# Causal ALiBi attention layer followed by a routed expert feed-forward

A Trainium2 kernel in raw Bass, and a series of changes to it. Each change is traced through the code, then its result is given.

The kernel splits values into high and low float16 parts and projects keys, queries, values and router logits on the tensor engine. It then walks 8 batches of 4 head groups: the tensor engine makes scores, the scalar engine exponentiates them, Pool masks them, and the weighted sums pass through `ysb`, `invert`, `normalise` and `pack` into `yp` for the output projection. During these loops the vector engine routes tokens to experts, and Pool scatters their rows into `xs_d`. The last phase runs 39 tiles through `up`, `gelu`, `low`, `down` and `combine`, with hidden slots rotating by 3 and row slots by 8. Each engine follows its own instruction stream, and counting semaphores such as `h_made`, `hl_made` and `y_normal` order them.

## The inputs

The reference program's inputs, by name, type and shape:

~~~text
L0_attn_x: float32 [8, 512, 256]
L0_attn_W_kqv: float32 [256, 768]
L0_attn_b_kqv: float32 [768]
L0_attn_W_proj: float32 [256, 256]
L0_attn_b_proj: float32 [256]
L0_attn_slopes: float32 [16]
L0_ffn_Wg: float32 [256, 8]
L0_ffn_W1: float32 [8, 256, 512]
L0_ffn_W2: float32 [8, 512, 256]
~~~

## The kernel

This version passes the check below. Parts that the changes do not touch are left out, as marked.

~~~python
from contextlib import ExitStack
import concourse.bass as bass
from concourse import mybir
F32, F16, BF16 = mybir.dt.float32, mybir.dt.float16, mybir.dt.bfloat16
I32, U32 = mybir.dt.int32, mybir.dt.uint32
ALU = mybir.AluOpType
ACT = mybir.ActivationFunctionType
AX = mybir.AxisListType.X
P = 128
B, S, E, H, D = 8, 512, 256, 16, 16
T = B * S
NT = T // P
TB = S // P
EC = E // P
X, FF = 8, 512
FC = FF // P
CAP = T // X
SLOTS = 8
AHEAD = 4
OUT_BANKS = (4, 5, 0, 1)
HID_BANKS = (2, 3, 6)
HID = len(HID_BANKS)
ROWS_FIRST = 3
TILES = NT + X
WORK = TILES - 1
HG = 4
NG = H // HG
NP = H // 2
WS = 256.0
WQ = 16.0
SCORE = 1.0 / (4.0 * WQ * WQ)
POS = 32.0
SHIFT = 32768.0
NEG = -1e30 / SCORE
FAR_Q = -60000.0
EPS = 1e-5
HALF = 64
R_DATA = 3
BLOCKS = 3
ROWS = BLOCKS * D
R_SHIFT = R_DATA + ROWS
R_FREE = R_SHIFT + 2
QROWS = ROWS + 2
FARS = HALF - R_FREE
FAR = -(-S // (2 * FARS + 1))
MID = 256
VW = D + 1
ROW = 2 * E + 4
BITS = 30
ROUTED = 4
SCATTERS = ((5, 4), (6, 4))
HALVES = 3
NO_TOKEN = 1 << 20
UNITS = [((0, 3),), ((1, 3),), ((0, 2), (0, 0)), ((1, 2), (1, 0)), ((0, 1), (1, 1))]
NU = len(UNITS)
PIECES = [(0, (0,)), (1, (0,)), (0, (1, 3)), (1, (1, 3)), (None, (2,))]
PARTS = [(c, j) for c in range(2) for j in range(len(PIECES))]
NSJ = len(PARTS)
SLOTS_ROW = NSJ * NG
LEAD = 10
STEPS = [(0, u) for u in (1, 8, 15, 22, 29, 36)] + [(n, u) for n in range(1, ROUTED) for u in (2, 8, 14)]
at_slot = lambda n, u: (n + u // SLOTS_ROW, u % SLOTS_ROW // NSJ, u % NSJ)
COUNT_AT = {at_slot(n, u): it for it, (n, u) in enumerate(STEPS)}
TOTAL_AT = {at_slot(n, u + 5): it for it, (n, u) in enumerate(STEPS)}
TAKE_AT = {at_slot(n, u + 6): it for it, (n, u) in enumerate(STEPS)}
assert 2 * len(STEPS) == BITS
UNITS_BY = lambda n, u: min((n * SLOTS_ROW + u + LEAD) // 2, NU * NG * (B - 1))
UNITS_AT = lambda n, u: range(UNITS_BY(n, u) if n + u else 0, UNITS_BY(n, u + 1))
TURN = SLOTS_ROW - LEAD + 1
PROJECT = {(2, 7): 0, (2, 9): 1, (3, 4): 2, (3, 7): 3}
RESIDUAL = {(2, 8): 0, (3, 0): 1, (3, 5): 2, (3, 8): 3}
W_AT = (0, 512, 1024, 896)
W_ALL = 1280
PIECES_AT = {3: (0,), 6: (1, 2, 3)}
NQ = 4
def layer(nc, x, w_kqv, b_kqv, w_proj, b_proj, slopes, wg, w1, w2, out):
    x_t = x.rearrange("b (t p) e -> b p t e", p=P)
    qk_d = [nc.dram_tensor(f"{n}_parts", [B, 2, r, NP * S], F16, kind="Internal").ap() for n, r in (("k", ROWS), ("q", QROWS))]
    xa_d = nc.dram_tensor("x_plus_attention", [T, E], F32, kind="Internal").ap()
    ws_d = nc.dram_tensor("expert_parts", [X, P, 2, 2, 1024], F16, kind="Internal").ap()
    xs_d = nc.dram_tensor("sorted_rows", [TILES * P, ROW], F16, kind="Internal").ap()
# ... lines 82 to 84 left out
    with ExitStack() as ctx:
        def sb(name, shape, dt):
            return ctx.enter_context(nc.sbuf_tensor(name, shape, dt))
        def sem(name):
            return ctx.enter_context(nc.semaphore(name))
        def sems(name, n=2):
            return [sem(f"{name}{i}") for i in range(n)]
        ps = ctx.enter_context(nc.psum_tensor("ps", [P, 8, 512], F32))
# ... lines 93 to 155 left out
        K_POS, K_ONES = slice(0, 3), slice(32, 34)
        K_FAR, Q_FAR = slice(64, 64 + 2 * FARS), slice(96, 96 + 2 * FARS)
        wk_f = yn_all[:, :, :].rearrange("p a b -> p (a b)")[:, 0:EC * (3 * E + X)].rearrange("p (k c) -> p k c", k=EC)
        flat = pr_all[:, :, :].rearrange("p a b -> p (a b)")
        at = [0]
        def cut(n_bytes, dt, pattern=None, **dims):
            n = n_bytes // 4
            v = flat[:, at[0]:at[0] + n]
            at[0] += n
            assert at[0] <= 8 * W_ALL
            v = v if dt == F32 else v.bitcast(dt)
            return v.rearrange(pattern, **dims) if pattern else v
# ... lines 168 to 214 left out
        s_made, exp_made, sel_made = sem("s_made"), sem("exp_made"), sem("sel_made")
        y_zero, y_made, y_copied, y_normal = sem("y_zero"), sem("y_made"), sem("y_copied"), sem("y_normal")
        pj_made, xadd_made = sem("pj_made"), sem("xadd_made")
        cnt_made, tot_made = sem("cnt_made"), sem("tot_made")
        rt_dve, rt_pe = sem("rt_dve"), sem("rt_pe")
        pos_made, scattered, list_init, w1_in, w2_in = sem("pos_made"), sem("scattered"), sem("list_init"), sem("w1_in"), sem("w2_in")
        xs_in, xT_in, h_made, hg_made, hh_made, hl_made, o_made, ob_made = (
            sems("xs_in", SLOTS), sems("xT_in", SLOTS), sem("h_made"), sem("hg_made"), sem("hh_made"),
            sem("hl_made"), sem("o_made"), sem("ob_made"))
        xg_in, ob_out = sems("xg_in", SLOTS), sems("ob_out", SLOTS)
        rec_made = sem("rec_made")
        consts = sem("consts")
        apart = sem("apart")
        zrows_in, bias_made, xb_made = sem("zrows_in"), sem("bias_made"), sem("xb_made")
        yp_in, xr_made = sems("yp_in", NG), sem("xr_made")
        zeros, marks_read, tot_read = sem("zeros"), sem("marks_read"), sem("tot_read")
        prt_made, thr_made = sem("prt_made"), sem("thr_made")
        block = ctx.enter_context(nc.Block())
        def after(eng, signal, value):
            if not isinstance(value, int) or value > 0:
                eng.wait_ge(signal, value)
        def wait_apart(eng, signal, value):
            eng.wait_ge(signal, value)
            eng.sem_inc(apart, 1)
        def halves(st, rows):
            return [st[HALF * e + rows.start:HALF * e + rows.stop] for e in range(2)]
        @block.sync
        def _(sp):
            sp.dma_start(xin[0], x_t[0]).then_inc(x_in[0], 16)
            sp.dma_start(wk_f[:, :, 0:3 * E], w_kqv.rearrange("(k p) c -> p k c", p=P)).then_inc(w_in, 16)
            sp.dma_start(wk_f[:, :, 3 * E:], wg.rearrange("(k p) c -> p k c", p=P)).then_inc(w_in, 16)
            for c in range(4):
                sp.dma_start(bqk[:, c:c + 1], b_kqv[c * P:(c + 1) * P].rearrange("(h d) -> d h", d=D),
                             allow_slow_non_contiguous=True).then_inc(w_in, 16)
            sp.dma_start(sl[0:3, 0, :], slopes.partition_broadcast(3)).then_inc(sl_in, 16)
            sp.dma_start(wp[:, :, :], w_proj.rearrange("(i p) n -> p i n", p=P)).then_inc(cst_in, 16)
            sp.dma_start(bv[:, :], b_kqv[2 * E:3 * E].rearrange("(i p) -> p i", p=P),
                         allow_slow_non_contiguous=True).then_inc(cst_in, 16)
            sp.dma_start(xb[:, :], b_proj.partition_broadcast(P)).then_inc(cst_in, 16)
            def constant_rows():
                sp.wait_ge(consts, 1)
                sp.wait_ge(zeros, 4)
                def constants(dst, src):
                    n = dst.shape[0]
                    sp.dma_start(dst, c_rows[src][:, None, :].broadcast_to([n, dst.shape[1], S])).then_inc(rows_in[0], 16)
                for e in range(2):
                    r0 = HALF * e
# ... lines 262 to 267 left out
            def alibi_rows():
                sp.wait_ge(al_made, 2)
                for p in range(2):
                    sp.dma_start(qs[HALF:HALF + 3, p, 1], qs[0:3, 1, 0]).then_inc(rows_in[1], 16)
                sp.wait_ge(rows_in[1], 32)
                sp.dma_start(qs[0:3, 1, 0], qs[0:3, 0, 0]).then_inc(rows_in[2], 16)
            def load_group(n, g):
                p, cs = n % 2, slice(2 * g, 2 * g + 2)
                for e in range(2):
                    for dst, src in ((ks[HALF * e + R_DATA:HALF * e + R_SHIFT, p, cs], qk_d[0]),
                                     (qs[HALF * e + R_DATA:HALF * e + R_FREE, p, e, cs], qk_d[1])):
                        v = src[n, g // 2].rearrange("r (c e n) -> r e c n", e=2, n=S)
                        sp.dma_start(dst, v[:, e, 2 * (g % 2):2 * (g % 2) + 2, :]).then_inc(grp_in[p][g], 16)
            def store_parts(n, c):
                sp.wait_ge(lo_made, 4 * n + c + 1)
                both, again = ((0, 2), (1, 0))[c // 2]
                v = qk_d[c // 2][n, c % 2, :, :]
                sp.dma_start(v[both * D:(both + 2) * D].rearrange("(s d) (h n) -> (d h) s n", s=2, n=S),
                             pt[n % 2][c]).then_inc(parts_out[n % 2][c], 16)
                sp.dma_start(v[again * D:(again + 1) * D].rearrange("d (h n) -> (d h) n", n=S),
                             pt[n % 2][c][:, 0, :]).then_inc(parts_out[n % 2][c], 16)
            def load_x(n):
                sp.dma_start(xr[:, :, :], x_t[n]).then_inc(xr_in, 16)
            for n in range(B):
                if n == 1:
                    sp.wait_ge(const_made, 11)
                    sp.dma_start(qk_d[1][:, :, ROWS:QROWS, :].rearrange("b a r m -> (b a) (r m)"),
                                 empty[0:2 * B, 0:S][:, None, :].broadcast_to([2 * B, 2 * NP, S])).then_inc(zrows_in, 16)
                if n == 2:
                    constant_rows()
# ... lines 298 to 321 left out
            def store_quarter(q):
                x_, a_, j = q // NQ, q % NQ // 2, q % 2
                sp.wait_ge(we_lo, q + 1)
                for part in range(2):
                    sp.dma_start(ws_d[x_, :, part, a_, j * 512:(j + 1) * 512], wq_part[j][part]).then_inc(we_out[j], 16)
            def shift_rows(n):
                sp.wait_ge(c_made, n + 1)
                for e in range(2):
                    for r in range(2):
                        row = HALF * e + R_SHIFT + r
                        sp.dma_start(qs[row:row + 1, n % 2, e].rearrange("p c (t q) -> p (c t) q", q=P),
                                     cc[NP * TB * e:NP * TB * (e + 1), r, :]).then_inc(c_in[n % 2], 16)
            def pack(G):
                half, r0 = G // 2, HALF * (G % 2)
                sp.wait_ge(y_normal, G + 1)
                if half >= HALVES:
                    sp.wait_ge(pj_made, TB * ((half - HALVES) // 2 + 1))
                for j in range(HG):
                    sp.dma_start(yp[r0 + D * j:r0 + D * (j + 1), half % HALVES, :], yn[32 * j:32 * j + D, G % 2, :]
                                 ).then_inc(yp_in[G % NG], 16)
            def store_sum(n):
                sp.wait_ge(xadd_made, TB * (n + 1))
                sp.dma_start(xa_t[n], xr[:, :, :]).then_inc(xa_out, 16)
# ... lines 345 to 351 left out
            for n in range(B):
                for g in range(NG):
# ... lines 354 to 358 left out
                    if n == B - 1 and g == 0:
# ... lines 360 to 362 left out
                        for a_ in range(2):
                            sp.dma_start(w1_sb[:, :, a_, :], ws_d[:, :, a_, 0, :].rearrange("x p w -> p x w")).then_inc(w1_in, 16)
                    if n == B - 1 and g == 2:
                        sp.wait_ge(s_made, NSJ * NG * (B - 1))
# ... lines 367 to 376 left out
                    if n < B - 2:
                        sp.wait_ge(s_made, NSJ * (NG * n + g + 1))
                        load_group(n + 2, g)
                    if NG * n + g >= 2 and g != 2 and (n, g) != (B - 1, NG - 1):
                        pack(NG * n + g - 2)
            def load_rows(s, q):
                sp.dma_start_transpose(out=xT[:, q], in_=xs_d[s * P:(s + 1) * P, 0:2 * E]).then_inc(xT_in[q], 16)
            def load_tokens(s, q):
                sp.dma_start(token[:, q, :], xs_words[s * P:(s + 1) * P, E:E + 2]).then_inc(xs_in[q], 16)
            sp.wait_ge(y_made, NG * B - 1)
            strips = {1: NG * B - 3, 2: NG * B - 2, 3: NG * B - 1}
            for q in range(SLOTS):
                load_rows(q, q)
                if q in strips:
                    pack(strips[q])
                if q % 2:
                    load_tokens(q - 1, q - 1)
                    load_tokens(q, q)
            store_sum(B - 1)
            for s in range(SLOTS, SLOTS + ROWS_FIRST):
                sp.wait_ge(h_made, s - SLOTS + 1)
                load_rows(s, s % SLOTS)
            for k in range(1, WORK // SLOTS):
                for q in range(SLOTS):
                    s = k * SLOTS + q
                    sp.wait_ge(h_made, s + ROWS_FIRST - SLOTS + 1)
                    load_rows(s + ROWS_FIRST, (q + ROWS_FIRST) % SLOTS)
                    sp.wait_ge(ob_out[q], k * 16)
                    load_tokens(s, q)
            for s in range(WORK // SLOTS * SLOTS, WORK):
                if s + ROWS_FIRST < WORK:
                    sp.wait_ge(h_made, s + ROWS_FIRST - SLOTS + 1)
                    load_rows(s + ROWS_FIRST, (s + ROWS_FIRST) % SLOTS)
                sp.wait_ge(ob_out[s % SLOTS], 16 * (WORK // SLOTS))
                load_tokens(s, s % SLOTS)
            for q in range(SLOTS):
                sp.wait_ge(ob_out[q], 16 * (WORK // SLOTS + (q < WORK % SLOTS)))
        @block.gpsimd
        def _(pool):
            step = [0]
            def mark(ins):
                step[0] += 1
                ins.then_inc(pool_step, 1)
                pool.wait_ge(pool_step, step[0])
# ... lines 421 to 428 left out
            def halves_of_rows(n):
                pool.wait_ge(xn_made, n + 1)
                v = xnp[:, n * TB:(n + 1) * TB, :]
                mark(pool.tensor_copy(v[:, :, 0:E], xn))
                pool.tensor_tensor(v[:, :, E:2 * E], xn, v[:, :, 0:E], ALU.subtract).then_inc(xw_made, 1)
# ... lines 434 to 475 left out
            def ints(pattern, n, b0, out_ap, chan=0):
                mark(pool.iota(iot[:, 0:n], pattern=pattern, base=b0, channel_multiplier=chan))
                mark(pool.tensor_copy(out_ap, iot[:, 0:n]))
# ... lines 479 to 496 left out
            def expert_low(q):
                j = q % 2
                pool.wait_ge(we_hi, q + 1)
                pool.tensor_tensor(wq_part[j][1], wq[j], wq_part[j][0], ALU.subtract).then_inc(we_lo, 1)
            def normalise(G):
                pool.wait_ge(rec_made, G + 1)
                if G >= 2:
                    pool.wait_ge(yp_in[(G - 2) % NG], 16 * HG * ((G - 2) // NG + 1))
                pool.tensor_tensor(yn[:, G % 2, :], ysb[:, G % 2, :], rec_wide[:, :], ALU.mult).then_inc(y_normal, 1)
            def add_bias(n):
                pool.wait_ge(xr_in, 16 * (n + 1))
                pool.tensor_tensor(xr[:, :, :], xr[:, :, :], xb[:, None, :].broadcast_to([P, TB, E]), ALU.add).then_inc(xr_made, 1)
            def scatter(t):
                pool.indirect_dma_start(out=xs_words, out_offset=bass.IndirectOffsetOnAxis(ap=pos[:, t:t + 1].bitcast(U32), axis=0),
                                        in_=xnp[:, t, :].bitcast(I32), in_offset=None).then_inc(scattered, 16)
            pool.wait_ge(bias_made, 1)
            for q in range(NQ):
                expert_low(q)
            pool.dma_start(xs_words.rearrange("(s p) c -> p s c", p=P),
                           empty[:, :].bitcast(I32)[:, None, :].broadcast_to([P, TILES, ROW // 2])).then_inc(list_init, 16)
            sent = 0
            for n in range(B):
# ... lines 519 to 521 left out
                for g in range(NG):
                    G = NG * n + g
                    for c in range(2):
                        pool.wait_ge(exp_made, NSJ * G + (c + 1) * len(PIECES))
                        h0 = HG * (g % 2) + 2 * c
                        for h in (h0, h0 + 1):
                            c0 = h * W_ALL if h < 7 else h * W_ALL + P - S
                            v = flat[:, c0:c0 + 3 * S].rearrange("p (t q) -> p t q", q=S)
                            v = v[:, :, 0:P] if h < 7 else v[:, :, S - P:S]
                            pool.affine_select(out=v, in_=v, compare_op=ALU.is_ge, fill=0.0, base=0,
                                               pattern=[[0, 3], [1, P]], channel_multiplier=-1).then_inc(sel_made, 1)
                        v = pr_all[:, h0:h0 + 2, W_AT[3]:W_AT[3] + P]
                        pool.affine_select(out=v, in_=v, compare_op=ALU.is_ge, fill=0.0, base=0,
                                           pattern=[[0, 2], [1, P]], channel_multiplier=-1).then_inc(sel_made, 1)
                        if c == 0 and n < X - 1:
                            expert_low(NQ * (n + 1) + g)
                    if G >= 2:
                        normalise(G - 2)
                    if n == 0 and g == 1:
                        pool.wait_ge(xb_made, 1)
                        add_bias(0)
                    elif n > 1 and g == 0:
                        add_bias(n - 1)
                    for row, each in SCATTERS:
                        for _ in range(each if row == n else 0):
                            scatter(sent)
                            sent += 1
            assert sent == NT
            normalise(NG * B - 2)
            add_bias(B - 1)
            normalise(NG * B - 1)
            def tile_c(s, k, q):
                wait_apart(pool, xs_in[q], 16 * (k + 1))
                pool.indirect_dma_start(out=xg[:, q, :], out_offset=None, in_=xa_d,
                                        in_offset=bass.IndirectOffsetOnAxis(ap=token[:, q, 0:1].bitcast(U32), axis=0),
                                        bounds_check=T - 1, oob_is_err=False).then_inc(xg_in[q], 16)
            def scatter_c(s, k, q):
                wait_apart(pool, ob_made, s + 1)
                pool.indirect_dma_start(out=out_rows, out_offset=bass.IndirectOffsetOnAxis(ap=token[:, q, 0:1].bitcast(U32), axis=0),
                                        in_=ob[:, q, :], in_offset=None,
                                        bounds_check=T - 1, oob_is_err=False).then_inc(ob_out[q], 16)
            pool.wait_ge(y_made, NG * B)
            mark(pool.memset(xg[:, :, :], 0.0))
            pool.wait_ge(xa_out, 16 * B)
# ... lines 566 to 579 left out
        def _(act):
            def root(n):
                act.wait_ge(stats, n + 1)
                act.activation(std[:, :], mv[:, :, 1], ACT.Sqrt, bias=epst[:, 0:1]).then_inc(std_made, 1)
            def take_rows(n):
                act.wait_ge(t_made, n + 1)
                after(act, v_made, 4 * (n - 1))
                for a_ in range(1 if n else 2):
                    act.activation(xt[n % 2][:, a_].rearrange("p k n -> p (k n)"), bank[a_].bitcast(F16),
                                   ACT.Copy).then_inc(t_used, 1)
            for n in (1, 2):
                act.dma_start(xin[n], x_t[n]).then_inc(x_in[n], 16)
# ... lines 592 to 596 left out
            for k in range(EC):
                act.activation(w_h[:, k, 0:2 * E].rearrange("p (c d h) -> p c d h", d=D, h=8),
                               wk_f[:, k, 0:2 * E].rearrange("p (c h d) -> p c d h", d=D, h=8),
                               ACT.Copy, scale=WQ).then_inc(w_split, 1)
            act.activation(w_h[:, :, 2 * E:], wk_f[:, :, 2 * E:], ACT.Copy, scale=WS).then_inc(w_split, 1)
            act.activation(bqk[:, :], bqk[:, :], ACT.Copy, scale=WQ).then_inc(act_step, 1)
            act.wait_ge(act_step, 2)
            take_rows(0)
            root(1)
            for n in range(B):
                def hi(c):
                    act.wait_ge(qk_made, 4 * n + c + 1)
                    after(act, parts_out[n % 2][c], 32 * (n // 2))
                    act.activation(pt[n % 2][c][:, 0, :], bank[2 + c], ACT.Identity, bias=bqk[:, c:c + 1]).then_inc(hi_made, 1)
# ... lines 611 to 619 left out
                for t in range(TB):
                    act.wait_ge(v_made, 4 * n + t + 1)
                    vb = bank[6 + t % 2]
                    act.activation(vt[:, n, t, :, 0:D], vb[:, 0:E].rearrange("p (h d) -> p h d", h=H), ACT.Copy, scale=1.0 / WS)
                    act.activation(lg[:, 4 * n + t, :], vb[:, E:E + X], ACT.Copy, scale=1.0 / WS).then_inc(v_used, 1)
            act.wait_ge(lg_made, 1)
            act.activation(pe8[:, :, :], lg[:, :, :], ACT.Exp).then_inc(exp8, 1)
            def expert_high(q):
                j = q % 2
                act.wait_ge(we_in[j], 16 * (q // 2 + 1))
                after(act, we_out[j], 32 * (q // 2))
                act.activation(wq_part[j][0], wq[j], ACT.Copy, scale=WS)
                act.activation(wq[j], wq[j], ACT.Copy, scale=WS).then_inc(we_hi, 1)
            def copy_y(G):
                act.wait_ge(y_made, G + 1)
                after(act, y_normal, G - 1)
                act.activation(ysb[:, G % 2, :], bank[6], ACT.Copy).then_inc(y_copied, 1)
            for q in range(NQ):
                expert_high(q)
            for n in range(B):
                for g in range(NG):
                    G = NG * n + g
                    after(act, y_made, G - 1)
                    for k, (c, j) in enumerate(PARTS):
                        v = NSJ * G + k
                        h0, (e, ts) = HG * (g % 2) + 2 * c, PIECES[j]
                        src, c0 = bank[4 + v % 2], W_AT[ts[0]]
                        if e is None:
                            src, dst = src.rearrange("p (e n) -> p e n", e=2), pr_all[:, h0:h0 + 2, c0:c0 + S // 2]
                        else:
                            dst = pr_all[:, h0 + e, c0:c0 + S]
                        act.wait_ge(s_made, v + 1)
                        act.activation(dst, src, ACT.Exp, scale=SCORE).then_inc(exp_made, 1)
                        if k == 8 and G >= 1:
                            copy_y(G - 1)
                        if k == 5 and n < X - 1:
                            expert_high(NQ * (n + 1) + g)
            copy_y(NG * B - 1)
            def gelu(s):
                q = s % HID
                act.wait_ge(h_made, s + 1)
                after(act, hl_made, s - HID + 1)
                act.activation(hg[:, q, :], bank[HID_BANKS[q]], ACT.Gelu, scale=1.0 / WS).then_inc(hg_made, 1)
                act.wait_ge(hg_made, s + 1)
                after(act, o_made, s - HID + 1)
                act.activation(hh[:, q, 0, :], hg[:, q, :], ACT.Copy).then_inc(hh_made, 1)
            for s in range(WORK):
                gelu(s)
        @block.vector
        def _(dve):
            step = [0]
            def mark(ins):
                step[0] += 1
                ins.then_inc(dve_step, 1)
                dve.wait_ge(dve_step, step[0])
            def measure(n):
                dve.wait_ge(x_in[n % 3], 16 * (n // 3 + 1))
                for t in range(TB):
                    last = dve.bn_stats(bst[:, t, :], xin[n % 3][:, t, :])
                mark(last)
                after(dve, std_made, n)
                for t in range(TB):
                    last = dve.bn_aggr(mv[:, t, :], bst[:, t, :])
# ... lines 683 to 720 left out
            for n in range(B):
# ... lines 722 to 725 left out
                for c in range(4):
                    dve.wait_ge(hi_made, 4 * n + c + 1)
                    dve.scalar_tensor_tensor(out=pt[n % 2][c][:, 1, :], in0=bank[2 + c], scalar=bqk[:, c:c + 1],
                                             in1=pt[n % 2][c][:, 0, :], op0=ALU.add, op1=ALU.subtract).then_inc(lo_made, 1)
                if n < B - 1:
                    dve.wait_ge(t_made, n + 2)
# ... lines 732 to 742 left out
            dve.wait_ge(bias_made, 1)
            dve.tensor_tensor(xb[:, :], bank[7][:, 0:E], xb[:, :], ALU.add).then_inc(xb_made, 1)
            def row_max(n1, g, k):
                u = NU * (NG * n1 + g) + k
# ... lines 747 to 752 left out
                for c, t in UNITS[k][:0 if k == NU - 1 else None]:
                    w = P * (t + 1)
                    last = dve.tensor_reduce(mx[:, n1 % 2, :, 2 * g + c, t], ps[:, 2 * (u % 2):2 * (u % 2) + 2, c0:c0 + w],
                                             AX, ALU.max)
                    c0 += w
                last.then_inc(max_made, 1)
            def make_shift(n1):
                dve.wait_ge(ct_made, n1 + 1)
                if n1 >= 1:
                    dve.wait_ge(c_in[(n1 - 1) % 2], 64 * ((n1 - 1) // 2 + 1))
                v = bank[7][0:HALF, 256:256 + P]
                mark(dve.tensor_scalar(cc[:, 0, :], v, -1.0 / SHIFT, None, ALU.mult))
                dve.scalar_tensor_tensor(out=cc[:, 1, :], in0=v, scalar=-1.0 / SHIFT, in1=cc[:, 0, :],
                                         op0=ALU.mult, op1=ALU.subtract).then_inc(c_made, 1)
            def invert(G):
                dve.wait_ge(y_copied, G + 1)
                mark(dve.transpose(yt[:, :, :].rearrange("p b c -> p (b c)"), ysb[:, G % 2, :]))
                mark(dve.reciprocal(rec[:, :], yt[:, :, D]))
                after(dve, y_normal, G)
                dve.transpose(rec_wide[:, :], rec[:, :, None].broadcast_to([P, S // 32, 32])
                              ).then_inc(rec_made, 1)
            def residual(n, t, src):
                dve.wait_ge(xr_made, n + 1)
                dve.wait_ge(pj_made, TB * n + t + 1)
                dve.tensor_tensor(xr[:, t, :], src, xr[:, t, :], ALU.add).then_inc(xadd_made, 1)
            for g in range(NG):
                for k in range(NU):
                    row_max(0, g, k)
# ... lines 781 to 786 left out
            def turn_back():
                dve.wait_ge(prt_made, 1)
                mark(dve.tensor_copy(prt, bank[7][:, 0:256]))
            def bisect_count(it):
                mark(dve.tensor_tensor(cand[:, :].bitcast(U32), thr[:, :].bitcast(U32).broadcast_to([P, 3]), bits[:, it, :],
                                       ALU.bitwise_or))
                with nc.allow_low_precision("counts up to 256 are exact"):
                    for j, marks in enumerate((hit, gtb, third)):
                        last = dve.tensor_scalar(marks[:, :, :], prt_e, cand[:, j:j + 1], None,
                                                 ALU.is_ge, ALU.add, accum_out=cnt1[:, j:j + 1])
                last.then_inc(cnt_made, 1)
            def bisect_take(it):
                dve.wait_ge(tot_made, it + 1)
                mark(dve.tensor_scalar(acc[:, :], bank[7][:, 384:387], float(CAP), None, ALU.is_ge))
                dve.sem_inc(tot_read, 1)
                for j in range(3):
                    mark(dve.copy_predicated(thr[:, :], acc[:, j:j + 1], cand[:, j:j + 1]))
                if it == BITS // 2 - 1:
                    dve.sem_inc(thr_made, 1)
# ... lines 806 to 808 left out
            TT = lambda *a, **k: mark(dve.tensor_tensor(*a, **k))
# ... lines 810 to 818 left out
            def mark_ties():
                dve.wait_ge(prt_made, 2)
                mark(dve.tensor_copy(thr8[:, :], bank[7][:, 0:P].rearrange("p (e a) -> p e a", e=X)[:, :, 0]))
                TT(gtb[:, :, :], pr[:, :, :], e8(thr8), ALU.is_gt)
                with nc.allow_low_precision("counts up to 32 are exact"):
                    mark(dve.tensor_reduce(cnt[:, :], gtb[:, :, :], AX, ALU.add))
                dve.sem_inc(cnt_made, 1)
                TT(hit[:, :, :], pr[:, :, :], e8(thr8), ALU.is_equal)
            def places_left():
                dve.wait_ge(tot_made, BITS // 2 + 1)
                mark(dve.tensor_scalar(r8[:, 0, :], bank[7][:, 384:384 + X], -1.0, float(CAP), ALU.mult, ALU.add))
                dve.sem_inc(rt_dve, 1)
            def pick():
                offsets(rr[0], 1)
                TT(rr[0][:, :, :], rr[0][:, :, :], e8(r8[:, 0, :]), ALU.is_lt)
                TT(rr[0][:, :, :], rr[0][:, :, :], hit[:, :, :], ALU.mult)
                TT(rr[0][:, :, :], rr[0][:, :, :], gtb[:, :, :], ALU.max)
            def rank():
                mark(dve.tensor_reduce(r32[:, 0, :], by_t(rr[0]), AX, ALU.max))
                TT(rr[0][:, :, :], rr[0][:, :, :], t32(r32[:, 0, :]), ALU.is_ge)
                TT(rr[1][:, :, :], rr[0][:, :, :], pr[:, :, :], ALU.mult)
                mark(dve.scalar_tensor_tensor(out=rr[1][:, :, :], in0=rr[0][:, :, :], scalar=-1.0, in1=rr[1][:, :, :],
                                              op0=ALU.add, op1=ALU.add))
                mark(dve.tensor_reduce(r32[:, 1, :], by_t(rr[1]), AX, ALU.max))
                TT(rr[1][:, :, :], rr[1][:, :, :], t32(r32[:, 1, :]), ALU.is_equal)
            def choose():
                TT(rr[1][:, :, :], rr[1][:, :, :], rank8[:, :, :], ALU.mult)
                mark(dve.tensor_reduce(r32[:, 2, :], by_t(rr[1]), AX, ALU.max))
                TT(hit[:, :, :], rr[1][:, :, :], t32(r32[:, 2, :]), ALU.is_equal)
                dve.sem_inc(rt_dve, 1)
            def weigh():
                TT(rr[1][:, :, :], hit[:, :, :], pr[:, :, :], ALU.mult)
                mark(dve.tensor_reduce(r32[:, 3, :], by_t(rr[1]), AX, ALU.max))
                mark(dve.tensor_scalar(r32[:, 3, :], r32[:, 3, :], 1.0 / WS, None, ALU.mult))
                offsets(rr[0], 2)
            def lay_tiles():
                TT(rr[1][:, :, :], e8(r8[:, 2, :]), lim[:, :, :], ALU.is_gt)
                mark(dve.tensor_reduce(r8[:, 3, :], rr[1][:, :, :], AX, ALU.add))
                mark(dve.memset(r8[:, 0, :], 1.0))
                mark(dve.tensor_tensor_scan(r8[:, 4, :], r8[:, 0, :], r8[:, 3, :], 0.0, ALU.mult, ALU.add))
                TT(r8[:, 5, :], r8[:, 4, :], r8[:, 3, :], ALU.subtract)
                mark(dve.tensor_scalar(r8[:, 5, :], r8[:, 5, :], float(P), None, ALU.mult))
            def place_tokens():
                TT(rr[0][:, :, :], rr[0][:, :, :], e8(r8[:, 5, :]), ALU.add)
                TT(rr[0][:, :, :], rr[0][:, :, :], hit[:, :, :], ALU.mult)
                mark(dve.tensor_reduce(r32[:, 4, :], by_t(rr[0]), AX, ALU.add))
                mark(dve.tensor_copy(pos[:, :], r32[:, 4, :]))
                mark(dve.tensor_copy(xnp[:, :, 2 * E:2 * E + 2].bitcast(I32).rearrange("p t a -> p (t a)"), tok[:, :]))
                mark(dve.tensor_copy(xnp[:, :, 2 * E + 2:].bitcast(F32).rearrange("p t a -> p (t a)"), r32[:, 3, :]))
                dve.sem_inc(pos_made, 1)
# ... lines 869 to 892 left out
                            residual(n - 1, RESIDUAL[g, k], bank[7][:, 0:E])
                        if (n, g, k) == (0, 0, 1):
                            turn_back()
                        if (n, g, k) in TAKE_AT:
                            bisect_take(TAKE_AT[n, g, k])
                        if (n, g, k) in COUNT_AT:
                            bisect_count(COUNT_AT[n, g, k])
                        if n == ROUTED and (g, k) in routing:
                            routing[g, k]()
            def low(s):
                q = s % HID
                dve.wait_ge(hh_made, s + 1)
                dve.tensor_tensor(hh[:, q, 1, :], hg[:, q, :], hh[:, q, 0, :], ALU.subtract).then_inc(hl_made, 1)
            def combine(s, k, q):
                dve.wait_ge(o_made, s + 1)
                dve.wait_ge(xg_in[q], k * 16 + 16)
                after(dve, ob_out[q], k * 16)
                dve.scalar_tensor_tensor(out=ob[:, q, :], in0=bank[OUT_BANKS[q % len(OUT_BANKS)]][:, 0:E],
                                         scalar=token[:, q, 1:2].bitcast(F32), in1=xg[:, q, :],
                                         op0=ALU.mult, op1=ALU.add).then_inc(ob_made, 1)
            invert(NG * B - 2)
            invert(NG * B - 1)
            low(0)
            dve.wait_ge(xr_made, B)
            for j in range(2):
                dve.wait_ge(pj_made, TB * (B - 1) + 2 * j + 2)
                v = xr[:, 2 * j:2 * j + 2, :]
                dve.tensor_tensor(v, bank[7 - 2 * j].rearrange("p (t e) -> p t e", t=2), v, ALU.add).then_inc(xadd_made, 2)
            low(1)
            for s in range(WORK):
                if s + HID - 1 < WORK:
                    low(s + HID - 1)
                combine(s, s // SLOTS, s % SLOTS)
        @block.tensor
        def _(pe):
            pe.wait_ge(const_made, 4)
            def six(out, lhs, rhs):
                terms = [(0, 0), (0, 1), (1, 0)]
                for k in range(EC):
                    for j, (a_, b_) in enumerate(terms):
                        last = pe.matmul(out, lhs(a_, k), rhs(b_, k), start=(k == 0 and j == 0),
                                         stop=(k == EC - 1 and j == 2))
                return last
            def turn_rows(n):
                pe.wait_ge(xw_made, n + 1)
# ... lines 938 to 946 left out
            W = (w_h, w_l)
            for n in range(B):
                pe.wait_ge(t_used, 2 * n + 2)
                xt_n = xt[n % 2]
                for c in range(4):
                    after(pe, lo_made, 4 * (n - 1) + c + 1)
                    six(bank[2 + c], lambda a_, k: W[a_][:, k, c * P:(c + 1) * P],
                        lambda b_, k: xt_n[:, b_, k, :]).then_inc(qk_made, 1)
                if n < B - 1:
                    turn_rows(n + 1)
                for t in range(TB):
                    after(pe, v_used, 4 * n + t - 1)
                    six(bank[6 + t % 2][:, 0:E + X], lambda a_, k: xt_n[:, a_, k, t * P:(t + 1) * P],
                        lambda b_, k: W[b_][:, k, 2 * E:3 * E + X]).then_inc(v_made, 1)
            pe.wait_ge(lo_made, 4 * B)
            pe.wait_ge(v_used, NT)
# ... lines 963 to 1002 left out
            def with_v(G, blocks):
# ... lines 1004 to 1012 left out
                if t == TB - 1:
                    last.then_inc(y_made, 1)
            def turn_max(n1):
                pe.wait_ge(max_made, NU * NG * (n1 + 1))
                pe.transpose(bank[7][0:HALF, 256:256 + P], mx[:, n1 % 2].rearrange("p e c t -> p (e c t)"),
                             idf[:, :]).then_inc(ct_made, 1)
            def project(n, t, halves_, dst, begin=True):
                for i in halves_:
                    for g in (2 * i, 2 * i + 1):
                        pe.wait_ge(yp_in[g], 16 * HG * (n + 1))
                    last = pe.matmul(dst, yp[:, (2 * n + i) % HALVES, t * P:(t + 1) * P], wp[:, i, :], start=(begin and i == 0),
                                     stop=(i == 1), skip_group_check=True)
                if halves_[-1] == 1:
                    last.then_inc(pj_made, 1)
            def total(it):
                pe.wait_ge(cnt_made, it + 1)
                pe.matmul(bank[7][:, 384:387], own[:, :], cnt1[:, :], start=True, stop=True).then_inc(tot_made, 1)
            def over_limit():
                pe.wait_ge(cnt_made, BITS // 2 + 1)
                pe.matmul(bank[7][:, 384:384 + X], ones[:, :], cnt[:, :], start=True, stop=True).then_inc(tot_made, 1)
            def turn_chances():
                pe.wait_ge(pr_made, 1)
                v = pr[:, :, :].rearrange("p e t -> p (e t)").rearrange("p (m b) -> p m b", b=2)
                for b in range(2):
                    last = pe.transpose(bank[7][:, b * P:(b + 1) * P], v[:, :, b], idf[:, :])
                last.then_inc(prt_made, 1)
            def turn_limits():
                pe.wait_ge(thr_made, 1)
                pe.transpose(bank[7][:, 0:P], thr[:, 0:1].broadcast_to([P, P]), idf[:, :]).then_inc(prt_made, 1)
            pe.wait_ge(rows_in[0], 16 * 8)
            pe.wait_ge(zeros, 4)
# ... lines 1044 to 1052 left out
            def count_marks(k):
                pe.wait_ge(rt_dve, k)
                v = hit[:, :, :].rearrange("p e t -> p (e t)")
                pe.matmul(bank[7][:, 0:256], tri[:, :], v, start=True, stop=True)
                last = pe.matmul(bank[7][:, 256:512], ones[:, :], v, start=True, stop=True)
                last.then_inc(rt_pe, 1)
            for n in range(B):
                for g in range(NG):
                    G = NG * n + g
                    for k in range(NSJ):
# ... lines 1063 to 1085 left out
                        if (g, k) in PROJECT and n > 0:
# ... lines 1087 to 1091 left out
                                pe.wait_ge(marks_read, 2)
                            elif t == 0 and n < ROUTED:
                                pe.wait_ge(tot_read, len([a for a in STEPS if a < (n, 2 * NSJ)]))
                            project(n - 1, t, (0, 1), bank[7][:, 0:E])
            def experts_of(k):
                return pe.value_load(codes[0:1, bass.ds(k, 1)], min_val=0, max_val=X ** SLOTS - 1)
            def expert(code, j):
                return pe.snap((code // X ** j) % X, min_val=0, max_val=X - 1)
            def up(s, e):
                q, q8 = s % HID, s % SLOTS
                pe.wait_ge(xT_in[q8], s // SLOTS * 16 + 16)
                after(pe, hg_made, s - HID + 1)
                terms = [(0, 0), (0, 1), (1, 0)]
                for f in range(FC):
                    for k in range(EC):
                        for j, (a_, b_) in enumerate(terms):
                            c0 = k * FF + f * P
                            last = pe.matmul(bank[HID_BANKS[q]][:, f * P:(f + 1) * P],
                                             w1_sb[:, bass.ds(e, 1), a_, c0:c0 + P].rearrange("p x w -> p (x w)"),
                                             xT[:, q8, b_ * EC + k, :], start=(k == 0 and j == 0),
                                             stop=(k == EC - 1 and j == 2))
                last.then_inc(h_made, 1)
            def down(s, e):
                q, out = s % HID, bank[OUT_BANKS[s % len(OUT_BANKS)]]
                pe.wait_ge(hl_made, s + 1)
                after(pe, ob_made, s - len(OUT_BANKS) + 1)
                w2p = (w2_h, w2_l)
                for f in range(FC):
                    for j, (a_, b_) in enumerate([(0, 0), (0, 1), (1, 0)]):
                        last = pe.matmul(out[:, 0:E], hh[:, q, a_, f * P:(f + 1) * P],
                                         w2p[b_][:, bass.ds(e, 1), f * E:(f + 1) * E].rearrange("p x w -> p (x w)"),
                                         start=(f == 0 and j == 0), stop=(f == FC - 1 and j == 2))
                last.then_inc(o_made, 1)
            with_v(NG * B - 1, range(TB))
# ... lines 1126 to 1130 left out
            def work_out(s):
                if s < WORK:
                    if s % SLOTS == 0 and s:
                        code[0] = experts_of(s // SLOTS)
                    e[s] = expert(code[0], s % SLOTS)
# ... lines 1136 to 1140 left out
            def last_row(i):
                for t in range(TB):
                    project(B - 1, t, (i,), bank[7 - 2 * (t // 2)][:, t % 2 * E:(t % 2 + 1) * E], begin=(t % 2 == 0))
# ... lines 1144 to 1155 left out
_INS = ['L0_attn_x', 'L0_attn_W_kqv', 'L0_attn_b_kqv', 'L0_attn_W_proj', 'L0_attn_b_proj', 'L0_attn_slopes',
        'L0_ffn_Wg', 'L0_ffn_W1', 'L0_ffn_W2']
def kernel(**inputs):
# ... lines 1159 to 1164 left out
    for name in _INS:
        a = _np.ascontiguousarray(inputs[name])
        arrays[f"in_{name}_dram"] = a
        args.append(nc.dram_tensor(f"in_{name}_dram", a.shape, _mybir.dt.from_np(a.dtype), kind="ExternalInput").ap())
    args.append(nc.dram_tensor("out_0_dram", (B, S, E), _mybir.dt.float32, kind="ExternalOutput").ap())
# ... lines 1170 to 1173 left out
~~~

## The check

Each version is built for the chip and then run in the instruction-level simulator with its race detector on. The run must end, and the outputs must be finite and agree with the reference within bounds. A version can fail by a data race (a PSUM bank conflict among them), a semaphore race, a deadlock, NaN or inf, wrong values, a read of memory that it has not written, or a refusal by the build. The simulator fills memory that was never written with NaN and refuses most reads of bytes that still belong to an earlier tile.

## Change 1, to the kernel above

This one passes the check and is taken as given; a later change starts from it.

~~~diff
--- before.py
+++ after.py
@@ -21,6 +21,7 @@
 HID_BANKS = (2, 3, 6)
 HID = len(HID_BANKS)
 ROWS_FIRST = 3
+ROWS_ACT = 4
 TILES = NT + X
 WORK = TILES - 1
 HG = 4
@@ -383,16 +384,21 @@
                 sp.dma_start_transpose(out=xT[:, q], in_=xs_d[s * P:(s + 1) * P, 0:2 * E]).then_inc(xT_in[q], 16)
             def load_tokens(s, q):
                 sp.dma_start(token[:, q, :], xs_words[s * P:(s + 1) * P, E:E + 2]).then_inc(xs_in[q], 16)
-            sp.wait_ge(y_made, NG * B - 1)
-            strips = {1: NG * B - 3, 2: NG * B - 2, 3: NG * B - 1}
-            for q in range(SLOTS):
-                load_rows(q, q)
-                if q in strips:
-                    pack(strips[q])
-                if q % 2:
-                    load_tokens(q - 1, q - 1)
-                    load_tokens(q, q)
+            pack(NG * B - 3)
+            load_tokens(0, 0)
+            load_tokens(1, 1)
+            pack(NG * B - 2)
+            load_tokens(2, 2)
+            load_tokens(3, 3)
+            pack(NG * B - 1)
+            for q in range(ROWS_ACT):
+                sp.wait_ge(xT_in[q], 16)
+            load_rows(ROWS_ACT, ROWS_ACT)
             store_sum(B - 1)
+            for q in range(ROWS_ACT, SLOTS):
+                if q > ROWS_ACT:
+                    load_rows(q, q)
+                load_tokens(q, q)
             for s in range(SLOTS, SLOTS + ROWS_FIRST):
                 sp.wait_ge(h_made, s - SLOTS + 1)
                 load_rows(s, s % SLOTS)
@@ -654,6 +660,9 @@
                             copy_y(G - 1)
                         if k == 5 and n < X - 1:
                             expert_high(NQ * (n + 1) + g)
+            act.wait_ge(y_made, NG * B - 1)
+            for q in range(ROWS_ACT):
+                act.dma_start_transpose(out=xT[:, q], in_=xs_d[q * P:(q + 1) * P, 0:2 * E]).then_inc(xT_in[q], 16)
             copy_y(NG * B - 1)
             def gelu(s):
                 q = s % HID
~~~

## Change 2, to the kernel above

~~~diff
--- before.py
+++ after.py
@@ -49,6 +49,7 @@
 BITS = 30
 ROUTED = 4
 SCATTERS = ((5, 4), (6, 4))
+TURNED = 5 * NG
 HALVES = 3
 NO_TOKEN = 1 << 20
 UNITS = [((0, 3),), ((1, 3),), ((0, 2), (0, 0)), ((1, 2), (1, 0)), ((0, 1), (1, 1))]
@@ -535,7 +536,7 @@
                                            pattern=[[0, 2], [1, P]], channel_multiplier=-1).then_inc(sel_made, 1)
                         if c == 0 and n < X - 1:
                             expert_low(NQ * (n + 1) + g)
-                    if G >= 2:
+                    if 2 <= G < TURNED + 2:
                         normalise(G - 2)
                     if n == 0 and g == 1:
                         pool.wait_ge(xb_made, 1)
@@ -547,9 +548,7 @@
                             scatter(sent)
                             sent += 1
             assert sent == NT
-            normalise(NG * B - 2)
             add_bias(B - 1)
-            normalise(NG * B - 1)
             def tile_c(s, k, q):
                 wait_apart(pool, xs_in[q], 16 * (k + 1))
                 pool.indirect_dma_start(out=xg[:, q, :], out_offset=None, in_=xa_d,
@@ -766,8 +765,15 @@
                                          op0=ALU.mult, op1=ALU.subtract).then_inc(c_made, 1)
             def invert(G):
                 dve.wait_ge(y_copied, G + 1)
+                if G >= TURNED:
+                    dve.wait_ge(y_normal, G)
                 mark(dve.transpose(yt[:, :, :].rearrange("p b c -> p (b c)"), ysb[:, G % 2, :]))
                 mark(dve.reciprocal(rec[:, :], yt[:, :, D]))
+                if G >= TURNED:
+                    mark(dve.tensor_tensor(yt[:, :, 0:D], yt[:, :, 0:D], rec[:, :, None].broadcast_to([P, S // 32, D]), ALU.mult))
+                    dve.wait_ge(yp_in[(G - 2) % NG], 16 * HG * ((G - 2) // NG + 1))
+                    dve.transpose(yn[:, G % 2, :], yt[:, :, :].rearrange("p b c -> p (b c)")).then_inc(y_normal, 1)
+                    return
                 after(dve, y_normal, G)
                 dve.transpose(rec_wide[:, :], rec[:, :, None].broadcast_to([P, S // 32, 32])
                               ).then_inc(rec_made, 1)
~~~

For groups from `TURNED` on, `invert` on the vector engine scales `yt` and transposes it into `yn`, replacing `normalise` on the Pool engine. Two things are to be checked: whether the waits on `y_normal` in `invert` can always be met by the calls of `normalise` that remain, and whether each half of `yn` is rewritten only after `pack` has read it.

The Pool loop calls `normalise(G - 2)` for G from 2 to 21, so groups 0 to 19 give `y_normal` twenty increments. Their `rec_made` counts come from `invert(0)` to `invert(19)`, which still reach `.then_inc(rec_made, 1)`. `invert(20)` waits for 20. That call already held `after(dve, y_normal, G)` with the same value; the wait moves up over two instructions that signal only `dve_step`. From there each `invert(G)` adds one itself, so the next call's count is complete. The waits are met.

The half `yn[:, G % 2, :]` was last read by `pack(G - 2)`, four DMAs that add 64 to `yp_in[(G - 2) % NG]`. For G = 20 the wait asks for 320 on `yp_in[2]`, the full sum of packs 2, 6, 10, 14 and 18. `pack(18)` needs `y_normal` at 19, already passed, and `pj_made` at 16, the projections of batches 0 to 3, which read packs 0 to 15. The sync engine's wait for `s_made` at 210 ahead of it is met too, since `copy_y(20)`, which `invert(20)` awaits, follows a wait for 219.

The closing transpose out of `yt` is not marked. It increments `y_normal`, and the next `invert` waits for that count before writing `yt`.

Verdict: it passes the check.

Result: the version passed the check.

## Change 3, to the kernel above

~~~diff
--- before.py
+++ after.py
@@ -919,9 +919,10 @@
                 v = xr[:, 2 * j:2 * j + 2, :]
                 dve.tensor_tensor(v, bank[7 - 2 * j].rearrange("p (t e) -> p t e", t=2), v, ALU.add).then_inc(xadd_made, 2)
             low(1)
+            low(2)
             for s in range(WORK):
-                if s + HID - 1 < WORK:
-                    low(s + HID - 1)
+                if s + HID < WORK:
+                    low(s + HID)
                 combine(s, s // SLOTS, s % SLOTS)
         @block.tensor
         def _(pe):
~~~

The vector engine runs `low(2)` before the final loop and then calls `low` `HID` tiles ahead of `combine`. Two things are to be checked: whether `low(s + HID)` can finish without needing the `combine(s)` that follows it, and whether `hh[:, q, 1, :]` is overwritten only after `down(s)` has read it.

`low(s + 3)` waits for `hh_made` at s + 4, which `gelu(s + 3)` gives. That needs `up(s + 3)`, `hl_made` at s + 1 and `o_made` at s + 1. `low(s)` is earlier in the vector stream. `down(s)` waits for `low(s)` and for `ob_made` at s - 3, which is `combine(s - 4)`. `up(s + 3)` must precede `down(s + 3)` on the tensor engine, because the latter consumes its result. Any `down` ahead of it is therefore at most `down(s + 2)`, which needs `low(s + 2)` and `combine(s - 2)`. Both stand before `low(s + 3)`. The rows come from `load_rows(s + 3)`, which stands on the sync engine behind `ob_out` waits up to tile s - 9 and, from row 8 on, behind `store_sum(B - 1)`, whose additions precede `low(1)`. Nothing asks for `combine(s)`, so the call finishes.

The slot is q = s % 3. `down(s)` reads both halves of `hh[:, q]` and its last matmul increments `o_made`. In `gelu(s + 3)` the line `after(act, o_made, s - HID + 1)` waits for s + 1 before the copy that raises `hh_made` to s + 4. `low(s + 3)` writes `hh[:, q, 1, :]` only after that, so the read is over. Each of the 39 tiles still gets one `low`.

Verdict: it passes the check.

Result: the version passed the check.

## Change 4, on top of change 1

~~~diff
--- before.py
+++ after.py
@@ -928,9 +928,10 @@
                 v = xr[:, 2 * j:2 * j + 2, :]
                 dve.tensor_tensor(v, bank[7 - 2 * j].rearrange("p (t e) -> p t e", t=2), v, ALU.add).then_inc(xadd_made, 2)
             low(1)
+            low(2)
             for s in range(WORK):
-                if s + HID - 1 < WORK:
-                    low(s + HID - 1)
+                if s + HID < WORK:
+                    low(s + HID)
                 combine(s, s // SLOTS, s % SLOTS)
         @block.tensor
         def _(pe):
~~~

The vector engine runs `low(2)` ahead of the final loop and then calls `low` `HID` tiles ahead of `combine`, with the scalar queue issuing the first row loads. Two things are to be checked: whether `hh_made` can reach the count `low(s + HID)` awaits before `combine(s)` runs, and whether `hg` and `hh` slots are rewritten only after their last readers.

`hh_made` reaches s + 4 through `gelu(s + 3)`, whose inputs are `up(s + 3)`, `low(s)` and `down(s)`. `down(s)` asks for `ob_made` at s - 3, so for `combine(s - 4)`. Any `down` ahead of `up(s + 3)` on the tensor engine is at most `down(s + 2)`, which asks for `low(s + 2)` and `combine(s - 2)`. Rows 0 to 3 are issued by the scalar engine before its first `gelu`. Row 4 is issued before `store_sum(B - 1)` and rows 5 to 7 after it. That store needs `xadd_made` at 32, and the vector engine finishes those additions before `low(1)`. Later rows, `load_rows(s + 3)`, stand behind `ob_out` waits up to tile s - 9. No link leads to `combine(s)`.

The last reader of `hg[:, q, :]` for tile s is `low(s)`, and `gelu(s + 3)` waits for `hl_made` at s + 1 before rewriting it. The last reader of `hh[:, q]` is `down(s)`. `gelu(s + 3)` waits for `o_made` at s + 1 before half 0 is written, and `low(s + 3)` writes half 1 after the `hh_made` that follows. Both slots are free when rewritten.

Verdict: it passes the check.

Result: the version passed the check.

## Change 5, to the kernel above

~~~diff
--- before.py
+++ after.py
@@ -49,6 +49,7 @@
 BITS = 30
 ROUTED = 4
 SCATTERS = ((5, 4), (6, 4))
+TURNED = 5 * NG
 HALVES = 3
 NO_TOKEN = 1 << 20
 UNITS = [((0, 3),), ((1, 3),), ((0, 2), (0, 0)), ((1, 2), (1, 0)), ((0, 1), (1, 1))]
@@ -535,7 +536,7 @@
                                            pattern=[[0, 2], [1, P]], channel_multiplier=-1).then_inc(sel_made, 1)
                         if c == 0 and n < X - 1:
                             expert_low(NQ * (n + 1) + g)
-                    if G >= 2:
+                    if 2 <= G < TURNED + 2:
                         normalise(G - 2)
                     if n == 0 and g == 1:
                         pool.wait_ge(xb_made, 1)
~~~

A constant `TURNED` is added, and the Pool loop calls `normalise(G - 2)` only while `G` is below `TURNED + 2`. Two things are to be checked: whether `y_normal` still reaches every count that `pack`, `copy_y` and `invert` await, and whether `yn` holds the normalised values of each group that `pack` stores into `yp`.

`normalise` holds the only increment of `y_normal`. With `TURNED` at 20 the loop calls it for G from 2 to 21, groups 0 to 19, so the count reaches 20. The next call is `normalise(NG * B - 2)`, behind the loop. `invert(21)` waits for 21 at `after(dve, y_normal, G)`, and `pack(20)` waits for `G + 1`, also 21. The vector and sync engines stop there.

Pool would have to finish its loop to supply the 21st increment. At G = 23 and c = 1 it waits for `exp_made` at 230 + 10 = 240. The scalar engine's stream has `copy_y(22)` at k = 8 of that group, after 239 exponentials, and `copy_y(22)` waits for `y_normal` at 21. Even if nothing holds the scalar engine sooner, 240 cannot arrive, Pool never leaves group 23, and the circle is closed.

Groups 20 to 29 also have no writer of `yn`; `pack(20)` would store group 18's half. It stops at its `y_normal` wait first, so the deadlock comes before any wrong value.

Verdict: it deadlocks.

Result: the version deadlocked.

~~~text
DeadlockException: Deadlock detected!
simulate(): machine quiescent with 30 timeline(s) still parked — deadlock:
  core 0 I-1450: parked on SemWait { wait: SyncWait { sync_type: semaphore, id: 162, ant_name: Some("exp_made"), wait_mode: sem_ge_imm, wait_value: Some(240), wait_reg: None }, receive_overhead_ns: 35 }
  core 0 I-1451: parked on DeviceAcquire { device: Engine { engine: Pool, component: WAIT_STAGE }, role: OTHER, parts: DeviceParts { mask: 65535, mode: 0 } }
  core 0 I-1452: parked on DeviceAcquire { device: Engine { engine: Pool, component: WAIT_STAGE }, role: OTHER, parts: DeviceParts { mask: 65535, mode: 0 } }
  core 0 I-1454: parked on DeviceAcquire { device: Engine { engine: Pool, component: WAIT_STAGE }, role: OTHER, parts: DeviceParts { mask: 65535, mode: 0 } }
[cut]
~~~
